# A change to a kernel

A Trainium2 kernel in Tile for eight cores. Each change is traced through the code before it is run; then its result is given, and at the end why.

## The kernel

This version passes the check below. Parts that the changes do not touch are left out, as marked.

~~~python
import math
from contextlib import ExitStack
import ml_dtypes
import numpy as np
import concourse.bass as bass
from concourse import mybir
BF = mybir.dt.bfloat16
F32 = mybir.dt.float32
U32 = mybir.dt.uint32
I32 = mybir.dt.int32
A = mybir.AluOpType
AF = mybir.ActivationFunctionType
AX = mybir.AxisListType
# ... lines 14 to 25 left out
def kernel(tc, ins, outs):
    nc = tc.nc
    out = outs[0]
    V, S, G, T, SP = nc.vector, nc.scalar, nc.gpsimd, nc.tensor, nc.sync
# ... lines 30 to 38 left out
    tie_r = np.stack([np.ones(2048), np.ones(2048), -(ids // 64) * 64 * eps, -(ids % 64) * eps])
    tie_l = np.zeros((8, 4, 256))
    for r in range(8):
        own = np.concatenate([ids[128 * r : 128 * r + 128], ids[1024 + 128 * r : 1152 + 128 * r]])
        tie_l[r] = np.stack([(own // 64) * 64 * eps, (own % 64) * eps, np.ones(256), np.ones(256)])
# ... lines 44 to 47 left out
    sb = es.enter_context(tc.sbuf_pool(name="sb", bufs=1))
    wk = es.enter_context(tc.sbuf_pool(name="wk", bufs=2))
    ps = es.enter_context(tc.psum_pool(name="ps", bufs=1))
    def t_(shape, dt, name):
        return sb.tile(shape, dt, name=name)
    def big(shape, dt=F32):
        return ps.tile(shape, dt, name="big", bufs=2)
    def sm(shape, dt=F32):
        return ps.tile(shape, dt, name="sm", bufs=4)
    pid = SP.partition_id()
    X = t_([128, 3, 128], BF, "X")
    V.memset(X[:, 2, :], 0.0)
# ... lines 60 to 64 left out
    for i in range(2):
        SP.dma_start(out=X[:, i, :], in_=xd[0, bass.ds(pid * 128 + 1024 * i, 128), :])
    SP.dma_start(out=X[0:1, 2, :], in_=xd[0, bass.ds((pid * 128 + 2047) % 2048, 1), :])
    SP.dma_start(out=X[1:2, 2, :], in_=xd[0, bass.ds(pid * 128 + 1023, 1), :])
# ... lines 69 to 71 left out
    G.dma_start(out=cols[:, 4:5], in_=ins["L0_attn_time_mix"][0, 0, :].rearrange("(p o) -> p o", o=1))
    G.dma_start(out=cols[:, 2:3], in_=ins["L0_attn_time_decay"][:, :])
    S.dma_start(out=WA[:, 0, :], in_=ins["L0_attn_Wk"][:, :])
    S.dma_start(out=WA[:, 1, :], in_=ins["L0_attn_Wv"][:, :])
    G.dma_start(out=WA[:, 2, :], in_=ins["L0_attn_Wr"][:, :])
    G.dma_start(out=WA[:, 3, :], in_=ins["L0_attn_Wo"][:, :])
    G.dma_start(out=cols[:, 3:4], in_=ins["L0_attn_time_first"][:, :])
# ... lines 79 to 82 left out
    V.memset(B1[:].bitcast(U32), 0)
# ... lines 84 to 106 left out
    SP.dma_start(out=WQ[0:8, 3, :], in_=ins["L1_ffn_router_w"][:, :])
    bqc = t_([128, 1], BF, "bqc")
    V.memset(bqc[:], 0.0)
    for g in range(4):
        SP.dma_start(
            out=bqc[32 * g : 32 * g + 8, :],
            in_=ins["L1_attn_bq"][8 * (g % 2) : 8 * (g % 2) + 8].rearrange("(p o) -> p o", o=1),
        )
    BV = t_([128, 16], BF, "BV")
    V.memset(BV[:], 0.0)
    SP.dma_start(out=BV[0:1, :], in_=ins["L1_attn_bv"][:].rearrange("(o e) -> o e", o=1))
    ones = t_([128, 256], BF, "ones")
    V.memset(ones[:], 1.0)
    ident = t_([128, 128], BF, "ident")
    G.affine_select(
        out=ident[:], in_=ones[:, 0:128], pattern=[[1, 128]], base=0, channel_multiplier=-1,
        compare_op=A.is_equal, fill=0.0,
    )
    jrow = t_([128, 128], F32, "jrow")
    G.iota(jrow[:], pattern=[[1, 128]], base=1, channel_multiplier=0, allow_small_or_imprecise_dtypes=True)
    ebase = t_([128, 2, 8], F32, "ebase")
# ... lines 128 to 133 stand in the diff
    scb = t_([128, 2, 128], BF, "scb")
    modT = t_([128, 12], F32, "modT")
    gaB = t_([128, 4, 128], F32, "gaB")
    gs = t_([128, 4, 128], F32, "gs")
    addc = t_([128, 6], F32, "addc")
    V.memset(addc[:], 0.0)
    V.memset(addc[:, 1:5:3], 1.0)
    def modulation(l):
        c_, o_ = cols[:, l : l + 1], sc_f[:, l : l + 1]
        if l == 0:
            S.activation(th[:], cols[:, 0:2], AF.Tanh, scale=0.5)
        V.scalar_tensor_tensor(out=sc[:, l : l + 1], in0=th[:, l : l + 1], scalar=1.0, in1=c_, op0=A.add, op1=A.mult)
        V.scalar_tensor_tensor(out=o_, in0=th[:, l : l + 1], scalar=1.0, in1=c_, op0=A.add, op1=A.mult)
        pm = sm([128, 6])
        for i in range(6):
            T.matmul(pm[:, i : i + 1], lhsT=wmod[:, l, i * 128 : (i + 1) * 128], rhs=sc[:, l : l + 1], start=True, stop=True)
        V.scalar_tensor_tensor(out=modT[:, 6 * l : 6 * l + 6], in0=pm[:], scalar=0.5, in1=addc[:], op0=A.mult, op1=A.add)
    def gates_pe(l):
        V.tensor_scalar(out=scb[:, l, :], in0=ones[:, 0:128], scalar1=sc_f[:, l : l + 1], scalar2=None, op0=A.mult)
        pg = sm([128, 2, 128])
        for i in range(2):
            T.matmul(pg[:, i, :], lhsT=scb[:, l, :], rhs=wmod[:, l, 256 + 384 * i : 384 + 384 * i], start=True, stop=True)
        return pg
    def gates(l, pg, i):
        v_, g_, o_ = pg[:, i, :], gs[:, 2 * l + i, :], gaB[:, 2 * l + i, :]
        V.tensor_scalar(out=g_, in0=v_, scalar1=0.0, scalar2=2.0, op0=A.is_ge, op1=A.mult)
        V.tensor_scalar(out=g_, in0=g_, scalar1=-1.0, scalar2=None, op0=A.add)
        V.scalar_tensor_tensor(out=o_, in0=v_, scalar=0.5, in1=g_, op0=A.mult, op1=A.mult)
        V.scalar_tensor_tensor(out=o_, in0=o_, scalar=0.25, in1=g_, op0=A.max, op1=A.mult)
# ... lines 163 to 173 left out
    def ln_stats(xt, n, act=False):
# ... lines 175 to 180 left out
        V.tensor_scalar(out=rs[:, 0:n], in0=mv[:, 0:n, 1], scalar1=1e-5, scalar2=None, op0=A.add)
# ... lines 182 to 184 left out
        else:
            G.tensor_tensor(out=rs[:, 0:n], in0=rs[:, 0:n], in1=nhalf[:, 0:n], op=A.pow)
# ... lines 187 to 191 left out
    def ln_T(xt, ci, si, out):
        xh = ln_stats(xt, 1)
        pt = sm([128, 128], BF)
        T.transpose(pt[:], xh[:, 0, :], ident[:])
        V.tensor_scalar(out=out, in0=pt[:], scalar1=modT[:, ci : ci + 1], scalar2=modT[:, si : si + 1],
                        op0=A.mult, op1=A.add)
    def warm(n):
        pd = big([128, 512])
        for _ in range(n):
# ... lines 201 to 207 left out
    pg0 = gates_pe(0)
# ... lines 209 to 212 left out
    def part(i0, i1, p):
        for i in range(i0, i1):
            V.bn_stats(out=st[0:p, i, :], in_=X[0:p, i, :])
            V.bn_aggr(out=mv[0:p, i, :], in_=st[0:p, i, :])
        V.tensor_scalar(out=rs[0:p, i0:i1], in0=mv[0:p, i0:i1, 1], scalar1=1e-5, scalar2=None, op0=A.add)
        S.activation(rs[0:p, i0:i1], rs[0:p, i0:i1], AF.Ln)
        S.activation(rs[0:p, i0:i1], rs[0:p, i0:i1], AF.Exp, scale=-0.5)
    def norm(i0, i1, p):
        for i in range(i0, i1):
            V.tensor_scalar(out=xh[0:p, i, :], in0=X[0:p, i, :], scalar1=mv[0:p, i, 0:1], scalar2=rs[0:p, i : i + 1],
                            op0=A.subtract, op1=A.mult)
    part(0, 2, 128)
    V.tensor_copy(out=mixc[:, 0:1], in_=cols[:, 4:5])
    V.tensor_scalar(out=mixc[:, 1:2], in0=cols[:, 4:5], scalar1=-1.0, scalar2=1.0, op0=A.mult, op1=A.add)
    part(2, 3, 2)
    S.activation(ntd[:], cols[:, 2:3], AF.Exp)
    V.tensor_scalar(out=ntd[:], in0=ntd[:], scalar1=-1.0, scalar2=None, op0=A.mult)
    pw = sm([128, 4, 128], BF)
    for i in range(4):
        T.transpose(pw[:, i, :], WA[:, i, :], ident[:])
# ... lines 233 to 239 left out
    pt = sm([128, 3, 128], BF)
    for i in range(2):
        T.transpose(pt[:, i, :], xh[:, i, :], ident[:])
    T.transpose(pt[:, 2, 0:2], xh[0:2, 2, :], ident[0:2, 0:2])
    hT = t_([128, 2, 129], BF, "hT0")
    V.tensor_scalar(out=hT[:, :, 1:129], in0=pt[:, 0:2, :], scalar1=modT[:, 1:2], scalar2=modT[:, 0:1],
                    op0=A.mult, op1=A.add)
    V.tensor_scalar(out=hT[:, :, 0], in0=pt[:, 2, 0:2], scalar1=modT[:, 1:2], scalar2=modT[:, 0:1],
                    op0=A.mult, op1=A.add)
    V.tensor_scalar(out=hT[:, 0, 0:1], in0=hT[:, 0, 0:1], scalar1=tab[:, 0:1], scalar2=None, op0=A.mult)
    kvr = []
    for i in range(3):
        p = sm([128, 2, 128])
        T.matmul(p[:], lhsT=WTm[:, 2 * i, :], rhs=hT[:, :, 1:129], start=True, stop=False)
        T.matmul(p[:], lhsT=WTm[:, 2 * i + 1, :], rhs=hT[:, :, 0:128], start=False, stop=True)
        kvr.append(p)
    warm(14)
    V.tensor_scalar(out=dcy[:, :, 1:129], in0=ones[:].rearrange("p (i f) -> p i f", i=2), scalar1=dec0[:, 1:2],
                    scalar2=None, op0=A.mult)
    gates(0, pg0, 0)
    kk = kkp[:, :, :, 1:129]
    S.activation(kk[:, 0], kvr[0][:], AF.Exp)
    V.tensor_scalar(out=kk[:, 0], in0=kk[:, 0], scalar1=E60, scalar2=None, op0=A.min)
    V.tensor_tensor(out=kk[:, 1], in0=kk[:, 0], in1=kvr[1][:], op=A.mult)
# ... lines 264 to 266 left out
        V.tensor_tensor_scan(out=inc[:, k].rearrange("p i f -> p (i f)"), data0=dcy[:].rearrange("p i f -> p (i f)"),
                             data1=kkp[:, k].rearrange("p i f -> p (i f)"), initial=0.0, op0=A.mult, op1=A.add)
    V.tensor_copy(out=esend[:], in_=inc[:, :, :, 128])
# ... lines 270 to 276 left out
    V.tensor_scalar(out=er[:], in0=er[:], scalar1=1e18, scalar2=1.0, op0=A.min, op1=A.add)
    loc = t_([128, 2, 2, 128], F32, "loc")
    for k in range(2):
        V.scalar_tensor_tensor(out=loc[:, k, :, :], in0=kk[:, k], scalar=uu[:, 0:1], in1=inc[:, k, :, 0:128],
                               op0=A.mult, op1=A.add)
    S.activation(er[:], er[:], AF.Ln)
    S.activation(er[:], er[:], AF.Exp, scale=-1.0)
    V.tensor_scalar(out=loc[:, 0, :, :], in0=loc[:, 0, :, :], scalar1=1e-9, scalar2=None, op0=A.add)
    decr = t_([128, 2, 128], F32, "decr")
    V.scalar_tensor_tensor(out=loc[:, 1, :, :], in0=loc[:, 1, :, :], scalar=1e-11, in1=er[:], op0=A.mult, op1=A.mult)
    V.scalar_tensor_tensor(out=decr[:], in0=dec0[:, 0:128].unsqueeze(1).to_broadcast([128, 2, 128]), scalar=1e-11,
                           in1=er[:], op0=A.mult, op1=A.mult)
    V.tensor_tensor(out=WoT[:], in0=pw[:, 3, :], in1=gaB[:, 0, :], op=A.mult)
    ev = t_([128, 2, 16], F32, "ev")
    V.tensor_copy(out=ev[:].rearrange("p k (i r) -> p k i r", i=2), in_=eall[:].rearrange("p r (k i) -> p k i r", k=2))
    cs = t_([128, 2, 16], F32, "cs")
    for k in range(2):
        V.tensor_tensor_scan(out=cs[:, k, :], data0=dec0[:, 128:129].to_broadcast([128, 16]), data1=ev[:, k, :],
                             initial=0.0, op0=A.mult, op1=A.add)
    cm = t_([128, 2, 2, 16], F32, "cm")
    V.tensor_tensor(out=cm[:], in0=cs[:].unsqueeze(2).to_broadcast([128, 2, 2, 16]),
                    in1=tab[:, 2:34].rearrange("p (i q) -> p i q", i=2).unsqueeze(1).to_broadcast([128, 2, 2, 16]), op=A.mult)
    car = t_([128, 2, 2], F32, "car")
    V.tensor_reduce(out=car[:], in_=cm[:], axis=AX.X, op=A.add)
# ... lines 301 to 303 left out
    po = sm([128, 2, 128])
    for i in range(2):
        V.scalar_tensor_tensor(out=den[:, i, :], in0=dec0[:, 0:128], scalar=car[:, 0, i : i + 1], in1=loc[:, 0, i, :],
                               op0=A.mult, op1=A.add)
# ... lines 308 to 310 left out
        V.scalar_tensor_tensor(out=num[:, i, :], in0=decr[:, i, :], scalar=car[:, 1, i : i + 1], in1=loc[:, 1, i, :],
                               op0=A.mult, op1=A.add)
    for i in range(2):
        V.tensor_tensor(out=rw[:, i, :], in0=num[:, i, :], in1=den[:, i, :], op=A.mult)
        T.matmul(po[:, i, :], lhsT=rw[:, i, :], rhs=WoT[:], start=True, stop=True)
    V.tensor_tensor(out=x1[:, 0, :], in0=po[:, 0, :], in1=X[:, 0, :], op=A.add)
    warm(14)
    x1_ins = V.tensor_tensor(out=x1[:, 1, :], in0=po[:, 1, :], in1=X[:, 1, :], op=A.add)
    WG = t_([128, 8, 512], BF, "WG")
    WU = t_([128, 8, 512], BF, "WU")
    WD = t_([128, 8, 4, 128], BF, "WD")
    V.tensor_copy(out=WG[:, 0, 0:1], in_=car[:, 0, 0:1])
    for a in range(0, 8, 4):
        SP.dma_start(out=WG[:, a : a + 4, :], in_=ins["L1_ffn_wg"][a : a + 4].rearrange("e d f -> d e f"))
        SP.dma_start(out=WU[:, a : a + 4, :], in_=ins["L1_ffn_wu"][a : a + 4].rearrange("e d f -> d e f"))
        SP.dma_start(
            out=WD[:, a : a + 4, :, :],
            in_=ins["L1_ffn_wd"][a : a + 4].rearrange("e (p c) d -> p e c d", c=4),
        )
    x2 = t_([128, 2, 128], F32, "x2")
    h2T = t_([128, 2, 128], BF, "h2T")
    xh = ln_stats(x1, 2, True)
    S.preload_act_table_set("gelu_and_others")
    pt = sm([128, 2, 128], BF)
    for t in range(2):
        T.transpose(pt[:, t, :], xh[:, t, :], ident[:])
    V.tensor_scalar(out=h2T[:], in0=pt[:], scalar1=modT[:, 4:5], scalar2=modT[:, 3:4], op0=A.mult, op1=A.add)
    acc = t_([128, 2, 128], F32, "acc")
# ... lines 339 to 374 stand in the diff
        py = sm([128, 128])
        for c in range(4):
            T.matmul(py[:], lhsT=gh[:, c, :], rhs=W2[:, e, c, :], start=(c == 0), stop=(c == 3))
        if e == 8:
            V.tensor_copy(out=acc[:, t, :], in_=py[:])
        else:
            V.scalar_tensor_tensor(out=acc[:, t, :], in0=py[:], scalar=gate[:, t, e : e + 1], in1=acc[:, t, :],
                                   op0=A.mult, op1=A.add)
    def l0_bias(t):
        pgt = sm([9, 128], BF)
        T.transpose(pgt[:], gateb[:, t, :], ident[:])
        gT = wk.tile([9, 128], BF, name="gT")
        V.tensor_copy(out=gT[:], in_=pgt[:])
        yield
        yield
        pb2 = sm([128, 128])
        T.matmul(pb2[:], lhsT=gT[:], rhs=B2[:], start=True, stop=True)
        V.tensor_tensor(out=acc[:, t, :], in0=pb2[:], in1=acc[:, t, :], op=A.add)
    HT = [t_([128, 8, 128], BF, f"HT{t}") for t in range(2)]
    h3T = t_([128, 2, 128], BF, "h3T")
    def l0_tail(t):
        V.tensor_tensor(out=acc[:, t, :], in0=acc[:, t, :], in1=gaB[:, 1, :], op=A.mult)
        V.tensor_tensor(out=x2[:, t, :], in0=acc[:, t, :], in1=x1[:, t, :], op=A.add)
        n = ln_part(x2[:, t, :])
        yield
        yield
        ln_norm(x2[:, t, :], n)
        yield
        pt = sm([128, 128], BF)
        T.transpose(pt[:], n[2][:], ident[:])
        V.tensor_scalar(out=h3T[:, t, :], in0=pt[:], scalar1=modT[:, 7:8], scalar2=modT[:, 6:7], op0=A.mult, op1=A.add)
        with tc.collective(replica_groups=ALL, shared_outs=[HT[t][:]], sems=1) as cc:
            n_inc = cc.remote_dma_broadcast_einops(HT[t][:], h3T[:, t, :], remote_sem=cc.sems[0], repeat="R p f -> S p R f")
            cc.wait_inc(cc.sems[0], n_inc, acquire=[HT[t][:]])
    def ln_part(x):
        st = wk.tile([128, 6], F32, name="lst")
        mv = wk.tile([128, 2], F32, name="lmv")
        rs = wk.tile([128, 1], F32, name="lrs")
        V.bn_stats(out=st[:], in_=x)
        V.bn_aggr(out=mv[:], in_=st[:])
        V.tensor_scalar(out=rs[:], in0=mv[:, 1:2], scalar1=1e-5, scalar2=None, op0=A.add)
        G.tensor_tensor(out=rs[:], in0=rs[:], in1=nhalf[:, 0:1], op=A.pow)
        return mv, rs, wk.tile([128, 128], BF, name="lxh")
    def ln_norm(x, n):
        V.tensor_scalar(out=n[2][:], in0=x, scalar1=n[0][:, 0:1], scalar2=n[1][:, 0:1], op0=A.subtract, op1=A.mult)
    def then(*gens):
        for g in gens:
            yield from g
    def step(side, n=1):
        for _ in range(n):
            next(side, None)
# ... lines 426 to 460 stand in the diff
        pg1 = gates_pe(1)
        yield
        gates(1, pg1, 0)
        yield
        gates(1, pg1, 1)
        V.tensor_scalar(out=gaBb[:], in0=gaB[:, 3, :], scalar1=1.0, scalar2=None, op0=A.mult)
        yield
        pq = sm([128, 4, 16], BF)
        for i in range(3):
            T.transpose(pq[:, i, :], WQ[:, i, :], ident[0:16, 0:16])
        T.transpose(pq[:, 3, 0:8], WQ[0:8, 3, :], ident[0:8, 0:8])
        for i in range(2):
            V.tensor_copy(
                out=stk[:, i, :].rearrange("p (a h x) -> p a h x", a=2, h=2)[:, :, :, 0:8],
                in_=pq[:, i, :].rearrange("p (h d) -> p h d", h=2).unsqueeze(1).to_broadcast([128, 2, 2, 8]),
            )
        V.tensor_copy(out=wvT[:], in_=pq[:, 2, :])
        V.tensor_copy(out=rwT[:], in_=pq[:, 3, 0:8])
        yield
        for g in range(4):
            V.tensor_scalar(out=kz[:, g : g + 1], in0=iop[:], scalar1=float(32 * g + 8), scalar2=None, op0=A.is_equal)
        V.tensor_reduce(out=kone[:], in_=kz[:], axis=AX.X, op=A.add)
        yield
        V.tensor_scalar(out=sel[:, 0:1], in0=iop[:], scalar1=7.5, scalar2=None, op0=A.is_lt)
        V.tensor_scalar(out=sel_f[:, 0:1], in0=iop[:], scalar1=31.5, scalar2=None, op0=A.is_gt)
# ... lines 486 to 491 stand in the diff
    NLB = 64
    Qs = t_([128, 2048], BF, "Qs")
    Qm = t_([128, 2048], BF, "Qm")
# ... lines 495 to 527 stand in the diff
            if g == 0:
                lb = sm([128, 128])
                T.matmul(lb[:], lhsT=Qs[rg : rg + 8, 0:128], rhs=Ks[rg : rg + 8, 0:128], start=True, stop=False)
                T.matmul(lb[:], lhsT=ident[:], rhs=tri[:], start=False, stop=True)
                V.tensor_reduce(out=LB[:, 0:1, h], in_=lb[:], axis=AX.X, op=A.max)
            j0 = 1 if g == 0 else 0
            lb = sm([128, 4, NLB])
            for j in range(j0, 4):
                i = 4 * g + j
                T.matmul(lb[:, j, :], lhsT=Qs[rg : rg + 8, 128 * i : 128 * i + 128],
                         rhs=Ks[rg : rg + 8, 0:NLB], start=True, stop=True)
            V.tensor_reduce(out=LB[:, 4 * g + j0 : 4 * g + 4, h], in_=lb[:, j0:4, :], axis=AX.X, op=A.max)
# ... lines 540 to 590 stand in the diff
        V.tensor_scalar(out=up[:, 0:n, :], in0=LB[:, 8 * t + j0 : 8 * t + 8, :], scalar1=WINDOW, scalar2=0.0,
# ... lines 592 to 611 stand in the diff
            nch = i // 4 + 1
# ... lines 613 to 619 stand in the diff
                             rhs=Ks[32 * h : 32 * h + 8, 512 * ch : 512 * ch + w], start=True, stop=not last)
                    if last:
                        T.matmul(s1[:, w - 128 : w], lhsT=ident[:], rhs=tri[:], start=False, stop=True)
                    V.tensor_reduce(out=pmx[:, h, ch : ch + 1], in_=s1[:, 0:w], axis=AX.X, op=A.max)
# ... lines 624 to 631 stand in the diff
        for h in range(2):
            rg = 32 * (2 * (j % 2) + h)
            T.matmul(st_[:, h, q0:512], lhsT=Ks[rg : rg + 9, 128 * j : 128 * j + 128],
                     rhs=Qm[rg : rg + 9, 512 * g + q0 : 512 * g + 512], start=True, stop=not diag)
# ... lines 636 to 642 stand in the diff
        for qt in range(max(0, j - 4 * g), 4):
            for h in range(2):
                T.matmul(po_[:, qt, h, :], lhsT=pT[:, h, 128 * qt : 128 * qt + 128], rhs=Vs[:, j, h, :],
                         start=(j == 0 and qt == 0 and h == 0), stop=(j == 4 * g + 3 and h == 1))
        if j == 4 * g + 3:
            rl = wk.tile([128, 4, 2, 1], F32, name="rl")
# ... lines 649 to 671 stand in the diff
                AT[t][:], att[:, 8 * t : 8 * t + 8, :], remote_sem=cc.sems[0], rearrange="R p S f -> S p R f")
            cc.wait_inc(cc.sems[0], n_inc, acquire=[AT[t][:]])
    x3 = t_([128, 2, 128], F32, "x3")
    h4T = t_([128, 2, 128], BF, "h4T")
# ... lines 676 to 683 stand in the diff
        n = ln_part(x3[:, t, :])
        yield
        yield
        ln_norm(x3[:, t, :], n)
        yield
        pt = sm([128, 128], BF)
        T.transpose(pt[:], n[2][:], ident[:])
        V.tensor_scalar(out=h4T[:, t, :], in0=pt[:], scalar1=modT[:, 10:11], scalar2=modT[:, 9:10], op0=A.mult, op1=A.add)
        yield
    def router(t):
        pl = sm([128, 8])
        T.matmul(pl[:], lhsT=h4T[:, t, :], rhs=rwT[:], start=True, stop=True)
        m4 = wk.tile([128, 8], F32, name="m4")
        ee = wk.tile([128, 8], F32, name="ee")
        s2 = wk.tile([128, 1], F32, name="s2")
        z4 = wk.tile([128, 1], F32, name="z4")
        wq = wk.tile([128, 2], F32, name="wq")
        rr = wk.tile([128, 2, 2], F32, name="rr")
        P3 = wk.tile([128, 2, 3], BF, name="P3")
        W3 = wk.tile([128, 2, 3, 8], BF, name="W3")
        V.max(out=m4[:], in_=pl[:])
        V.tensor_scalar(out=ee[:], in0=m4[:], scalar1=m4[:, 0:1], scalar2=None, op0=A.subtract)
        G.tensor_tensor(out=ee[:], in0=ebase[:, 0, :], in1=ee[:], op=A.pow)
        for s in range(2):
            V.tensor_scalar(out=oh[:, t, s, :], in0=pl[:], scalar1=m4[:, s : s + 1], scalar2=None, op0=A.is_equal)
        V.tensor_copy(out=ohb[:, t, :, 0:24].rearrange("p s (a b) -> p s a b", a=3),
                      in_=oh[:, t, :, :].unsqueeze(2).to_broadcast([128, 2, 3, 8]))
        yield
        yield
        V.tensor_reduce(out=z4[:], in_=ee[:], axis=AX.X, op=A.add)
        V.tensor_tensor(out=s2[:], in0=ee[:, 0:1], in1=ee[:, 1:2], op=A.add)
        V.scalar_tensor_tensor(out=s2[:], in0=z4[:], scalar=1e-6, in1=s2[:], op0=A.mult, op1=A.add)
        V.reciprocal(out=s2[:], in_=s2[:])
        V.tensor_scalar(out=ws[:, t, :], in0=ee[:, 0:2], scalar1=s2[:, 0:1], scalar2=None, op0=A.mult)
        V.tensor_scalar(out=wq[:], in0=ws[:, t, :], scalar1=1.0, scalar2=-1.0, op0=A.add, op1=A.add)
        V.tensor_copy(out=P3[:, :, 0], in_=wq[:])
        V.tensor_tensor(out=rr[:, 0, :], in0=wq[:], in1=P3[:, :, 0], op=A.subtract)
        V.tensor_copy(out=P3[:, :, 1], in_=rr[:, 0, :])
        V.tensor_tensor(out=P3[:, :, 2], in0=rr[:, 0, :], in1=P3[:, :, 1], op=A.subtract)
        V.tensor_tensor(out=W3[:], in0=oh[:, t, :, :].unsqueeze(2).to_broadcast([128, 2, 3, 8]),
                        in1=P3[:].unsqueeze(3).to_broadcast([128, 2, 3, 8]), op=A.mult)
        V.tensor_tensor(out=W3[:, 0], in0=W3[:, 0], in1=W3[:, 1], op=A.add)
        yield
        yield
        pwt = sm([24, 128], BF)
        T.transpose(pwt[:], W3[:, 0].rearrange("p a b -> p (a b)"), ident[:])
        wsnd = wk.tile([24, 128], BF, name="wsnd")
        V.tensor_copy(out=wsnd[:], in_=pwt[:])
        with tc.collective(replica_groups=ALL, shared_outs=[RW[t][0:24]], sems=1) as cc:
            n_inc = cc.remote_dma_broadcast_einops(RW[t][0:24], wsnd[:], remote_sem=cc.sems[0], repeat="R p f -> S p R f")
            cc.wait_inc(cc.sems[0], n_inc, acquire=[RW[t][0:24]])
        V.tensor_scalar(out=ohb[:, t, :, 32:35], in0=P3[:], scalar1=-1.0, scalar2=None, op0=A.mult)
        yield
        poh = sm([35, 2, 128], BF)
        for s in range(2):
            T.transpose(poh[:, s, :], ohb[:, t, s, 0:35], ident[:])
        V.tensor_copy(out=ohT[0:35, t, :, :], in_=poh[:])
        yield
    hh = t_([128, 8, 2, 4, 128], BF, "hh")
    def scale_wd():
        for e in range(8):
            V.tensor_tensor(out=WD[:, e], in0=WD[:, e], in1=gaBb[:].unsqueeze(1).to_broadcast([128, 4, 128]), op=A.mult)
            yield
    def l1_up(t, e):
        pg = sm([128, 4, 128])
        for c in range(4):
            T.matmul(pg[:, c, :], lhsT=WG[:, e, c::4], rhs=h4T[:, t, :], start=True, stop=True)
        sg = wk.tile([128, 4, 128], BF, name="sg", bufs=4)
        S.activation(sg[:], pg[:], AF.Silu)
        pu = sm([128, 4, 128])
# ... lines 754 to 757 left out
        else:
            ub = wk.tile([128, 4, 128], BF, name="ub16", bufs=4)
            S.activation(ub[:], pu[:], AF.Copy)
            V.tensor_tensor(out=hh[:, e, t, :, :], in0=ub[:], in1=sg[:], op=A.mult)
# ... lines 762 to 766 left out
    def rank(i, h):
        for s in range(2):
            for c in range(2):
                pr = sm([128, 512])
                T.matmul(pr[:], lhsT=ohT[:, i, s, :],
                         rhs=RW[h][:].rearrange("p r f -> p (r f)")[:, 512 * c : 512 * c + 512], start=True, stop=True)
                if h == 1 and c == 0:
                    jk = wk.tile([128, 512], BF, name="jka")
                    S.activation(jk[:], pr[:], AF.Sign, accum_out=cnt[:, i, s, 3:4])
                else:
                    k = c if h == 0 else 2
                    jk = wk.tile([128, 512], BF, name="jkv")
                    V.scalar_tensor_tensor(out=jk[:], in0=pr[:], scalar=0.0, in1=ones[:, 0:1].to_broadcast([128, 512]),
                                           op0=A.is_gt, op1=A.mult, accum_out=cnt[:, i, s, k : k + 1])
                yield
# ... lines 782 to 788 left out
    def keep(t):
        V.tensor_reduce(out=c4[:, t], in_=cnt[:, t, :, 0:3], axis=AX.X, op=A.add)
        V.scalar_tensor_tensor(out=rk[:, t, :], in0=c4[:, t, :], scalar=2.0, in1=cnt[:, t, :, 3], op0=A.mult, op1=A.add)
        V.scalar_tensor_tensor(out=rk[:, t, :], in0=rk[:, t, :], scalar=127.5, in1=ws[:, t, :], op0=A.is_lt, op1=A.mult)
    def slots(t, yy):
        for s in range(2):
            for e in range(8):
                if e == 0:
                    V.tensor_scalar(out=sl_[:, s, :], in0=yy[:, e, :], scalar1=oh[:, t, s, e : e + 1], scalar2=None, op0=A.mult)
                else:
                    V.scalar_tensor_tensor(out=sl_[:, s, :], in0=yy[:, e, :], scalar=oh[:, t, s, e : e + 1], in1=sl_[:, s, :],
                                           op0=A.mult, op1=A.add)
                if e % 4 == 3:
                    yield
    def finish_half(t):
        with tc.collective(replica_groups=ALL, shared_outs=[YA[t][:]], sems=1) as cc:
            n_inc = cc.remote_dma_broadcast_einops(YA[t][:], y[:, t, :], remote_sem=cc.sems[0], repeat="R p f -> S p R f")
            cc.wait_inc(cc.sems[0], n_inc, acquire=[YA[t][:]])
        (SP, S)[t].dma_start(out=ov[:, t], in_=YA[t][:])
    for t in range(2):
# ... lines 809 to 853 stand in the diff
        if e > 3:
            l1_down(0, e - 4, yy0)
    en = enter_moe(1)
    for e in range(4, 8):
        step(en)
        l1_down(0, e, yy0)
    drain(en)
    rt = router(1)
    yy1 = big([128, 8, 128])
    for e in range(8):
        step(rt)
        l1_up(1, e)
        if e > 1:
            l1_down(1, e - 2, yy1)
    drain(rt)
    for e in range(6, 8):
        l1_down(1, e, yy1)
    drain(rank(1, 0))
    drain(slots(0, yy0))
    drain(rank(0, 1))
    drain(rank(1, 1))
    keep(0)
    V.scalar_tensor_tensor(out=ac[:, 0, :], in0=sl_[:, 0, :], scalar=rk[:, 0, 0:1], in1=x3[:, 0, :], op0=A.mult, op1=A.add)
    V.scalar_tensor_tensor(out=y[:, 0, :], in0=sl_[:, 1, :], scalar=rk[:, 0, 1:2], in1=ac[:, 0, :], op0=A.mult, op1=A.add)
    finish_half(0)
    keep(1)
    V.tensor_scalar(out=gw[:, 1, :], in0=oh[:, 1, 0, :], scalar1=rk[:, 1, 0:1], scalar2=None, op0=A.mult)
    V.scalar_tensor_tensor(out=gw[:, 1, :], in0=oh[:, 1, 1, :], scalar=rk[:, 1, 1:2], in1=gw[:, 1, :], op0=A.mult, op1=A.add)
    for e in range(8):
        V.scalar_tensor_tensor(out=(y if e == 7 else ac)[:, 1, :], in0=yy1[:, e, :], scalar=gw[:, 1, e : e + 1],
                               in1=(ac if e else x3)[:, 1, :], op0=A.mult, op1=A.add)
# ... lines 885 to 887 left out
~~~

## The check

Each version is built for the chip and then run in the instruction-level simulator with its race detector on. The run must end, and the outputs must be finite and agree with the reference within bounds. A version can fail by a data race, a semaphore race, a deadlock, NaN or inf, wrong values, a read of memory that it has not written, or a refusal by the build. The simulator fills memory that was never written with NaN and refuses most reads of bytes that still belong to an earlier tile. Tile gives a tile its slot at its first write; tiles of one tag take their slots in the order in which the code first writes them, while other ready work may be reordered; a deadlock over slots is found when the kernel is built.

## Change 1, to the kernel above

~~~diff
--- before.py
+++ after.py
@@ -128,6 +128,37 @@
     V.memset(ebase[:], math.e)
     nhalf = t_([128, 3], F32, "nhalf")
     V.memset(nhalf[:], -0.5)
+    ohb = t_([128, 2, 2, 39], BF, "ohb")
+    RW = [t_([39, 8, 128], BF, f"RW{t}") for t in range(2)]
+    gaBb = t_([128, 128], BF, "gaBb")
+    stk = t_([128, 2, 128], BF, "stk")
+    wvT = t_([128, 16], BF, "wvT")
+    rwT = t_([128, 8], BF, "rwT")
+    iop = t_([128, 1], F32, "iop")
+    kz = t_([128, 4], F32, "kz")
+    kone = t_([128, 1], F32, "kone")
+    sel = t_([128, 2], BF, "sel")
+    sel_f = t_([128, 2], F32, "sel_f")
+    selb = t_([128, 2, 128], BF, "selb")
+    zt = t_([128, 128], BF, "zt")
+    tri = t_([128, 128], BF, "tri")
+    triT = t_([128, 128], BF, "triT")
+    Mp = t_([128, 16, 128], BF, "Mp")
+    Vs = t_([128, 16, 2, 9], BF, "Vs")
+    bqc_f = t_([128, 1], F32, "bqc_f")
+    G.memset(stk[:], 0.0)
+    G.iota(iop[:], pattern=[[0, 1]], base=0, channel_multiplier=1, allow_small_or_imprecise_dtypes=True)
+    G.memset(zt[:], 0.0)
+    G.affine_select(out=tri[:], in_=zt[:], pattern=[[-1, 128]], base=0, channel_multiplier=1,
+                    compare_op=A.is_ge, fill=-1e30)
+    G.affine_select(out=triT[:], in_=zt[:], pattern=[[1, 128]], base=0, channel_multiplier=-1,
+                    compare_op=A.is_ge, fill=-1e30)
+    G.memset(Mp[:].bitcast(U32), 0)
+    G.memset(Vs[:, :, :, 8:9], 1.0)
+    G.memset(ohb[:], 0.0)
+    for t in range(2):
+        G.memset(RW[t][32:35, :, :], 1.0)
+        G.memset(RW[t][0:32, :, :], 0.0)
     sc_f = t_([128, 2], F32, "sc_f")
     th = t_([128, 2], F32, "th")
     sc = t_([128, 2], BF, "sc")
@@ -339,36 +370,33 @@
     gate = t_([128, 2, 9], F32, "gate")
     V.memset(gate[:, :, 8:9], 1.0)
     gateb = t_([128, 2, 9], BF, "gateb")
-    def l0_gate():
+    lg = t_([128, 2, 8], F32, "lg")
+    m8 = t_([128, 2, 8], F32, "m8")
+    msk = t_([128, 2, 8], F32, "msk")
+    zz = t_([128, 2], F32, "zz")
+    def l0_logits():
         pl = sm([128, 2, 8])
         for t in range(2):
             T.matmul(pl[:, t, :], lhsT=h2T[:, t, :], rhs=Wg[:], start=True, stop=False)
             T.matmul(pl[:, t, :], lhsT=ones[:, 0:128], rhs=BG[:], start=False, stop=True)
-        lg = wk.tile([128, 2, 8], F32, name="lg")
-        m8 = wk.tile([128, 2, 8], F32, name="m8")
-        msk = wk.tile([128, 2, 8], F32, name="msk")
-        zz = wk.tile([128, 2], F32, name="zz")
         V.tensor_copy(out=lg[:], in_=pl[:])
         for t in range(2):
             V.max(out=m8[:, t, :], in_=lg[:, t, :])
             V.tensor_scalar(out=msk[:, t, :], in0=lg[:, t, :], scalar1=m8[:, t, 1:2], scalar2=None, op0=A.is_ge)
             V.tensor_scalar(out=lg[:, t, :], in0=lg[:, t, :], scalar1=m8[:, t, 0:1], scalar2=None, op0=A.subtract)
             G.tensor_tensor(out=lg[:, t, :], in0=ebase[:, 0, :], in1=lg[:, t, :], op=A.pow)
-        yield
-        yield
-        for t in range(2):
-            V.tensor_reduce(out=zz[:, t : t + 1], in_=lg[:, t, :], axis=AX.X, op=A.add)
-            V.reciprocal(out=zz[:, t : t + 1], in_=zz[:, t : t + 1])
-            V.scalar_tensor_tensor(out=gate[:, t, 0:8], in0=lg[:, t, :], scalar=zz[:, t : t + 1], in1=msk[:, t, :],
-                                   op0=A.mult, op1=A.mult)
-        V.tensor_copy(out=gateb[:], in_=gate[:])
-        gates(0, pg0, 1)
+    def l0_gate(t):
+        V.tensor_reduce(out=zz[:, t : t + 1], in_=lg[:, t, :], axis=AX.X, op=A.add)
+        V.reciprocal(out=zz[:, t : t + 1], in_=zz[:, t : t + 1])
+        V.scalar_tensor_tensor(out=gate[:, t, 0:8], in0=lg[:, t, :], scalar=zz[:, t : t + 1], in1=msk[:, t, :],
+                               op0=A.mult, op1=A.mult)
+        V.tensor_copy(out=gateb[:, t, :], in_=gate[:, t, :])
     def l0_up(t, e):
-        ph = big([128, 4, 128])
+        ph = (sm if e % 3 == 2 else big)([128, 4, 128])
         for c in range(4):
             T.matmul(ph[:, c, :], lhsT=W1[:, e, c::4], rhs=h2T[:, t, :], start=True, stop=False)
             T.matmul(ph[:, c, :], lhsT=B1[:, e, c::4], rhs=ones[:, 0:128], start=False, stop=True)
-        gh = wk.tile([128, 4, 128], BF, name="gh", bufs=4)
+        gh = wk.tile([128, 4, 128], BF, name="gh", bufs=7)
         S.activation(gh[:], ph[:], AF.Gelu)
         return gh
     def l0_down(t, e, gh):
@@ -426,35 +454,6 @@
     def drain(side):
         for _ in side:
             pass
-    gaBb = t_([128, 128], BF, "gaBb")
-    stk = t_([128, 2, 128], BF, "stk")
-    wvT = t_([128, 16], BF, "wvT")
-    rwT = t_([128, 8], BF, "rwT")
-    iop = t_([128, 1], F32, "iop")
-    kz = t_([128, 4], F32, "kz")
-    kone = t_([128, 1], F32, "kone")
-    sel = t_([128, 2], BF, "sel")
-    sel_f = t_([128, 2], F32, "sel_f")
-    zt = t_([128, 128], BF, "zt")
-    tri = t_([128, 128], BF, "tri")
-    triT = t_([128, 128], BF, "triT")
-    Mp = t_([128, 16, 128], BF, "Mp")
-    Vs = t_([128, 16, 2, 9], BF, "Vs")
-    bqc_f = t_([128, 1], F32, "bqc_f")
-    def pool_consts():
-        G.memset(stk[:], 0.0)
-        G.iota(iop[:], pattern=[[0, 1]], base=0, channel_multiplier=1, allow_small_or_imprecise_dtypes=True)
-        G.memset(zt[:], 0.0)
-        G.affine_select(out=tri[:], in_=zt[:], pattern=[[-1, 128]], base=0, channel_multiplier=1,
-                        compare_op=A.is_ge, fill=-1e30)
-        G.affine_select(out=triT[:], in_=zt[:], pattern=[[1, 128]], base=0, channel_multiplier=-1,
-                        compare_op=A.is_ge, fill=-1e30)
-        G.memset(Mp[:].bitcast(U32), 0)
-        G.memset(Vs[:, :, :, 8:9], 1.0)
-        G.memset(ohb[:], 0.0)
-        for t in range(2):
-            G.memset(RW[t][32:35, :, :], 1.0)
-            G.memset(RW[t][0:32, :, :], 0.0)
     def prep():
         modulation(1)
         yield
@@ -486,6 +485,7 @@
         V.tensor_scalar(out=sel_f[:, 1:2], in0=iop[:], scalar1=39.5, scalar2=None, op0=A.is_lt)
         V.tensor_tensor(out=sel[:, 1:2], in0=sel_f[:, 0:1], in1=sel_f[:, 1:2], op=A.mult)
         V.tensor_copy(out=bqc_f[:], in_=bqc[:])
+        V.tensor_copy(out=selb[:], in_=sel[:].unsqueeze(2).to_broadcast([128, 2, 128]))
     RS8 = 1.0 / math.sqrt(8.0)
     SHIFT = 72.0 / RS8
     WINDOW = 148.0 / RS8
@@ -495,33 +495,33 @@
     Ks = t_([128, 2048], BF, "Ks")
     sqr = t_([128, 2, 1024], BF, "sqr")
     LB = t_([128, 16, 2], F32, "LB")
-    kmx = t_([128, 2, 2], F32, "kmx")
+    kmx = t_([128, 2, 4], F32, "kmx")
     att = t_([128, 16, 16], F32, "att")
     AT = [t_([128, 8, 16], F32, f"AT{t}") for t in range(2)]
     def put_m(src, i0, n):
         for h in range(2):
             V.tensor_copy(out=Mp[:, i0 : i0 + n, 8 + 32 * h :: 64],
                           in_=src[:, :, h : h + 1].to_broadcast([128, n, 2]))
-    def add_m(g):
-        pmt = sm([128, 512], BF)
+    def add_m(g, pmt=None):
+        if pmt is None:
+            pmt = sm([128, 512], BF)
         for j in range(4):
             T.transpose(pmt[:, 128 * j : 128 * j + 128], Mp[:, 4 * g + j, :], ident[:])
         sl = slice(512 * g, 512 * g + 512)
         V.tensor_tensor(out=Qm[:, sl], in0=pmt[:], in1=Qs[:, sl], op=A.add)
-    def kq(g, act):
-        src = HT[g // 2][:].rearrange("p r f -> p (r f)")[:, 512 * (g % 2) : 512 * (g % 2) + 512]
+    def proj(g, w):
+        pk_ = sm([128, 512])
+        T.matmul(pk_[:], lhsT=stk[:, w, :],
+                 rhs=HT[g // 2][:].rearrange("p r f -> p (r f)")[:, 512 * (g % 2) : 512 * (g % 2) + 512], start=True, stop=True)
+        return pk_
+    def put_k(g, pk_, act=False):
         sl = slice(512 * g, 512 * g + 512)
-        pk_ = sm([128, 512])
-        T.matmul(pk_[:], lhsT=stk[:, 1, :], rhs=src, start=True, stop=True)
         if act:
             S.activation(Ks[:, sl], pk_[:], AF.Identity, bias=kone[:, 0:1])
         else:
             V.tensor_scalar(out=Ks[:, sl], in0=pk_[:], scalar1=kone[:, 0:1], scalar2=None, op0=A.add)
-            yield
-        pq_ = sm([128, 512])
-        T.matmul(pq_[:], lhsT=stk[:, 0, :], rhs=src, start=True, stop=True)
-        V.tensor_scalar(out=Qs[:, sl], in0=pq_[:], scalar1=bqc_f[:, 0:1], scalar2=None, op0=A.add)
-        yield
+    def put_q(g, pq_):
+        V.tensor_scalar(out=Qs[:, 512 * g : 512 * g + 512], in0=pq_[:], scalar1=bqc_f[:, 0:1], scalar2=None, op0=A.add)
     def shift(g):
         for h in range(2):
             rg = 32 * h
@@ -540,51 +540,34 @@
         nm = wk.tile([128, 4, 2], F32, name="nm")
         V.tensor_scalar(out=nm[:], in0=LB[:, 4 * g : 4 * g + 4, :], scalar1=-1.0, scalar2=-SHIFT, op0=A.mult, op1=A.add)
         put_m(nm, 4 * g, 4)
-        yield
-        yield
-        add_m(g)
-        yield
     def values(t):
         pv_ = sm([128, 8, 16])
         for j in range(8):
             T.matmul(pv_[:, j, :], lhsT=HT[t][:, j, :], rhs=wvT[:], start=True, stop=False)
             T.matmul(pv_[:, j, :], lhsT=ones[:, 0:128], rhs=BV[:], start=False, stop=True)
         V.tensor_copy(out=Vs[:, 8 * t : 8 * t + 8, :, 0:8], in_=pv_[:].rearrange("p j (h d) -> p j h d", h=2))
-        yield
     fl = [t_([1, 1], I32, f"fl{t}") for t in range(2)]
-    def check(t):
-        sl = slice(1024 * t, 1024 * t + 1024)
-        V.tensor_tensor(out=sqr[:, 0, :], in0=Ks[:, sl], in1=Ks[:, sl], op=A.mult)
-        yield
-        V.tensor_tensor(out=sqr[:, 1, :], in0=Qs[:, sl], in1=Qs[:, sl], op=A.mult)
-        yield
-        yield
-        pn = sm([128, 2, 8, 2])
-        for w in range(2):
-            for j in range(8):
-                T.matmul(pn[:, w, j, :], lhsT=sqr[:, w, 128 * j : 128 * j + 128], rhs=sel[:], start=True, stop=True)
-        km = wk.tile([128, 2], BF, name="km")
-        qn = wk.tile([128, 8, 2], F32, name="qn")
-        V.tensor_reduce(out=kmx[:, t, :], in_=pn[:, 0, :, :].rearrange("p j h -> p h j"), axis=AX.X, op=A.max)
-        if t == 1:
-            V.tensor_tensor(out=kmx[:, 1, :], in0=kmx[:, 0, :], in1=kmx[:, 1, :], op=A.max)
-        V.tensor_scalar(out=km[:], in0=kmx[:, t, :], scalar1=1.03, scalar2=None, op0=A.mult)
-        V.tensor_copy(out=qn[:], in_=pn[:, 1])
-        yield
-        yield
-        pkm = sm([2, 128], BF)
-        T.transpose(pkm[:], km[:], ident[:])
-        kr = wk.tile([2, 1], F32, name="kr")
-        V.tensor_reduce(out=kr[:], in_=pkm[:], axis=AX.X, op=A.max)
-        dg = wk.tile([2, 2], BF, name="dg")
-        V.tensor_scalar(out=dg[:], in0=ident[0:2, 0:2], scalar1=kr[:, 0:1], scalar2=None, op0=A.mult)
-        yield
-        yield
-        pkb = sm([128, 2])
-        T.matmul(pkb[:], lhsT=ones[0:2, 0:128], rhs=dg[:], start=True, stop=True)
+    qn = t_([128, 2, 8, 2], F32, "qn")
+    def squares(g):
+        sl = slice(512 * g, 512 * g + 512)
+        o = slice(512 * (g % 2), 512 * (g % 2) + 512)
+        V.tensor_tensor(out=sqr[:, 0, o], in0=Ks[:, sl], in1=Ks[:, sl], op=A.mult)
+        V.tensor_tensor(out=sqr[:, 1, o], in0=Qs[:, sl], in1=Qs[:, sl], op=A.mult)
+    def k_norms(t, gg):
+        for h in range(2):
+            kn = sm([128, 512])
+            T.matmul(kn[:], lhsT=selb[:, h, :], rhs=sqr[:, 0, 512 * gg : 512 * gg + 512], start=True, stop=True)
+            V.tensor_reduce(out=kmx[:, h, 2 * t + gg : 2 * t + gg + 1], in_=kn[:], axis=AX.X, op=A.max)
+    def q_norms(t):
+        pn = sm([128, 8, 2])
+        for j in range(8):
+            T.matmul(pn[:, j, :], lhsT=sqr[:, 1, 128 * j : 128 * j + 128], rhs=sel[:], start=True, stop=True)
+        V.tensor_copy(out=qn[:, t], in_=pn[:])
+    bsb = [t_([128, 1], BF, f"bsb{t}") for t in range(2)]
+    def compare(t):
         kb = wk.tile([128, 2], F32, name="kb")
-        V.tensor_copy(out=kb[:], in_=pkb[:])
-        yield
+        V.tensor_reduce(out=kb[:], in_=kmx[:, :, 0 : 2 * t + 2], axis=AX.X, op=A.max)
+        V.tensor_scalar(out=kb[:], in0=kb[:], scalar1=1.03, scalar2=None, op0=A.mult)
         j0 = 1 - t
         n = 8 - j0
         up = wk.tile([128, 8, 2], F32, name="up")
@@ -592,20 +575,17 @@
                         op0=A.add, op1=A.max)
         V.tensor_tensor(out=up[:, 0:n, :], in0=up[:, 0:n, :], in1=up[:, 0:n, :], op=A.mult)
         ub = wk.tile([128, 8, 2], F32, name="ub")
-        V.tensor_tensor(out=ub[:, 0:n, :], in0=qn[:, j0:8, :], in1=kb[:].unsqueeze(1).to_broadcast([128, n, 2]), op=A.mult)
+        V.tensor_tensor(out=ub[:, 0:n, :], in0=qn[:, t, j0:8, :], in1=kb[:].unsqueeze(1).to_broadcast([128, n, 2]), op=A.mult)
         bad = wk.tile([128, 8, 2], F32, name="bad")
         V.tensor_tensor(out=bad[:, 0:n, :], in0=ub[:, 0:n, :], in1=up[:, 0:n, :], op=A.is_gt)
         bs = wk.tile([128, 1], F32, name="bs")
         V.tensor_reduce(out=bs[:], in_=bad[:, 0:n, :], axis=AX.XY, op=A.add)
-        bsb = wk.tile([128, 1], BF, name="bsb")
-        V.tensor_copy(out=bsb[:], in_=bs[:])
-        yield
-        yield
+        V.tensor_copy(out=bsb[t][:], in_=bs[:])
+    def flag(t):
         pbs = sm([1, 1])
-        T.matmul(pbs[:], lhsT=bsb[:], rhs=ones[:, 0:1], start=True, stop=True)
+        T.matmul(pbs[:], lhsT=bsb[t][:], rhs=ones[:, 0:1], start=True, stop=True)
         V.tensor_copy(out=fl[t][:], in_=pbs[:])
-        yield
-    def true_max(g):
+    def true_max(g, s1):
         tm = wk.tile([128, 4, 2], F32, name="tm")
         for j in range(4):
             i = 4 * g + j
@@ -613,7 +593,6 @@
             pmx = wk.tile([128, 2, 4], F32, name="pmx")
             for h in range(2):
                 for ch in range(nch):
-                    s1 = sm([128, 512])
                     w = min(512, 128 * (i + 1) - 512 * ch)
                     last = ch == nch - 1
                     T.matmul(s1[:, 0:w], lhsT=Qs[32 * h : 32 * h + 8, 128 * i : 128 * i + 128],
@@ -624,8 +603,8 @@
             V.tensor_reduce(out=tm[:, j, :], in_=pmx[:, :, 0:nch], axis=AX.X, op=A.max)
         V.tensor_scalar(out=tm[:], in0=tm[:], scalar1=-1.0, scalar2=None, op0=A.mult)
         put_m(tm, 4 * g, 4)
-        add_m(g)
-    def scores(g, j):
+        add_m(g, s1[:, 0:256].bitcast(BF))
+    def scores(g, j, pt="pT"):
         q0 = max(0, j - 4 * g) * 128
         diag = j >= 4 * g
         st_ = big([128, 2, 512])
@@ -636,7 +615,7 @@
         if diag:
             for h in range(2):
                 T.matmul(st_[:, h, q0 : q0 + 128], lhsT=ident[:], rhs=triT[:], start=False, stop=True)
-        pT = wk.tile([128, 2, 512], BF, name="pT", bufs=4)
+        pT = wk.tile([128, 2, 512], BF, name=pt, bufs=4)
         S.activation(pT[:, :, q0:512], st_[:, :, q0:512], AF.Exp, scale=RS8)
         return pT
     def weigh(g, j, pT, po_):
@@ -649,23 +628,25 @@
             V.reciprocal(out=rl[:], in_=po_[:, :, :, 8:9])
             V.tensor_tensor(out=att[:, 4 * g : 4 * g + 4, :].rearrange("p q (h d) -> p q h d", h=2),
                             in0=po_[:, :, :, 0:8], in1=rl[:].to_broadcast([128, 4, 2, 8]), op=A.mult)
-    def attend(groups):
+    def attend(groups, acc=None):
         pend = []
         for g in groups:
-            po_ = sm([128, 4, 2, 9])
+            po_ = acc if acc is not None else sm([128, 4, 2, 9])
             for j in range(4 * g + 4):
-                pend.append((g, j, scores(g, j), po_))
+                pend.append((g, j, scores(g, j, "pT" if acc is None else "pTr"), po_))
                 if len(pend) > 2:
                     weigh(*pend.pop(0))
-                yield
+                yield g, j
         for p in pend:
             weigh(*p)
     def redo(t):
         rv = nc.values_load(fl[t][0:1, 0:1], engines=[ET.PE, ET.DVE, ET.Activation], min_val=0, max_val=4096)
         with tc.If(rv > 0):
+            s1 = sm([128, 512])
+            po_ = sm([128, 4, 2, 9])
             for g in (2 * t, 2 * t + 1):
-                true_max(g)
-                drain(attend([g]))
+                true_max(g, s1)
+                drain(attend([g], po_))
     def exchange_att(t):
         with tc.collective(replica_groups=ALL, shared_outs=[AT[t][:]], sems=1) as cc:
             n_inc = cc.remote_dma_broadcast_einops(
@@ -676,8 +657,6 @@
     oh = t_([128, 2, 2, 8], F32, "oh")
     ws = t_([128, 2, 2], F32, "ws")
     ohT = t_([39, 2, 2, 128], BF, "ohT")
-    ohb = t_([128, 2, 2, 39], BF, "ohb")
-    RW = [t_([39, 8, 128], BF, f"RW{t}") for t in range(2)]
     def enter_moe(t):
         V.tensor_tensor(out=x3[:, t, :], in0=AT[t][:].rearrange("p r f -> p (r f)"), in1=gaB[:, 2, :], op=A.mult)
         V.tensor_tensor(out=x3[:, t, :], in0=x3[:, t, :], in1=x2[:, t, :], op=A.add)
@@ -809,45 +788,94 @@
         SP.dma_start(out=RW[t][35:39, :, :], in_=tie_r_d[:, 1024 * t : 1024 * t + 1024].rearrange("p (r f) -> p r f", r=8))
     SP.dma_start(out=ohT[35:39, :, 0, :], in_=tie_l_d[bass.ds(pid * 4, 4), :].rearrange("p (t f) -> p t f", t=2))
     SP.dma_start(out=ohT[35:39, :, 1, :], in_=tie_l_d[bass.ds(pid * 4, 4), :].rearrange("p (t f) -> p t f", t=2))
-    side = then(l0_gate(), l0_bias(0), prep())
-    prev = None
+    side = then(prep())
+    pend = []
     for n, (t, e) in enumerate([(t, e) for t in range(2) for e in (8, 0, 1, 2, 3, 4, 5, 6, 7)]):
-        gh = l0_up(t, e)
-        step(side, 1 if n < 3 else 2)
-        if prev:
-            l0_down(*prev)
-        prev = (t, e, gh)
-        if n == 0:
-            pool_consts()
+        pend.append((t, e, l0_up(t, e)))
+        if n == 1:
+            l0_logits()
+        if n == 4:
+            l0_gate(0)
+            gates(0, pg0, 1)
+        if n == 6:
+            l0_gate(1)
+        if 4 < n < 9:
+            step(side)
         if n == 9:
             drain(side)
-            side = then(l0_tail(0), l0_bias(1))
+        if n >= 4 or n == 2:
+            l0_down(*pend.pop(0))
+        if n > 4 and len(pend) > 2:
+            l0_down(*pend.pop(0))
+        if n == 8:
+            b0 = l0_bias(0)
+            step(b0)
+        if n == 10:
+            drain(b0)
+            side = l0_tail(0)
+        if n > 11:
             step(side)
-    l0_down(*prev)
+        if n == 14:
+            b1 = l0_bias(1)
+            step(b1)
+        if n == 16:
+            drain(b1)
+    for p in pend:
+        l0_down(*p)
     drain(side)
     tail1 = l0_tail(1)
     step(tail1)
-    drain(kq(0, True))
+    put_k(0, proj(0, 1), True)
+    put_q(0, proj(0, 0))
     step(tail1, 2)
-    sh = shift(0)
-    step(sh)
+    put_k(1, proj(1, 1), True)
+    pq1 = proj(1, 0)
     drain(tail1)
     S.preload_act_table_set("exp_and_others")
-    drain(values(0))
-    drain(sh)
-    def run(gen, side, per):
-        for _ in gen:
-            step(side, per)
-        drain(side)
-    run(attend([0]), then(kq(1, False), shift(1)), 2)
-    run(attend([1]), then(check(0), kq(2, False), shift(2), values(1)), 3)
-    redo(0)
-    exchange_att(0)
-    run(attend([2]), then(kq(3, False), shift(3), check(1)), 2)
-    run(attend([3]), then(enter_moe(0), router(0), scale_wd(), rank(0, 0)), 2)
+    shift(0)
+    put_q(1, pq1)
+    values(0)
+    add_m(0)
+    shift(1)
+    en0 = enter_moe(0)
+    rt0 = router(0)
+    wd = scale_wd()
+    plan = {
+        (0, 1): lambda: add_m(1),
+        (1, 0): lambda: squares(0),
+        (1, 1): lambda: squares(1),
+        (1, 2): lambda: (k_norms(0, 0), put_k(2, proj(2, 1))),
+        (1, 3): lambda: (put_q(2, proj(2, 0)), k_norms(0, 1)),
+        (1, 4): lambda: q_norms(0),
+        (1, 5): lambda: shift(2),
+        (1, 6): lambda: (values(1), compare(0)),
+        (1, 7): lambda: add_m(2),
+        (2, 1): lambda: flag(0),
+        (2, 2): lambda: put_k(3, proj(3, 1)),
+        (2, 3): lambda: (redo(0), exchange_att(0)),
+        (2, 4): lambda: (put_q(3, proj(3, 0)), squares(2)),
+        (2, 6): lambda: shift(3),
+        (2, 7): lambda: (squares(3), k_norms(1, 0)),
+        (2, 8): lambda: add_m(3),
+        (2, 10): lambda: (k_norms(1, 1), q_norms(1)),
+        (3, 0): lambda: compare(1),
+        (3, 2): lambda: flag(1),
+        (3, 3): lambda: step(en0),
+        (3, 5): lambda: step(en0, 2),
+        (3, 7): lambda: step(en0),
+        (3, 8): lambda: step(rt0),
+        (3, 10): lambda: step(rt0, 2),
+        (3, 12): lambda: drain(rt0),
+    }
+    for at in attend([0, 1, 2, 3]):
+        plan.get(at, lambda: None)()
+        if at[0] == 2:
+            step(wd)
+    drain(rank(0, 0))
     redo(1)
     exchange_att(1)
     S.preload_act_table_set("silu_and_others")
+    drain(wd)
     yy0 = big([128, 8, 128])
     for e in range(8):
         l1_up(0, e)
~~~

### Trace

1. Hunks in order.
- Constants: `ohb`, `RW`, `stk`, `tri`, `Mp`, `Vs` and others are declared early. The body of `pool_consts` becomes straight GpSimd code, and `selb` is new.
- L0 gate: split into `l0_logits` and `l0_gate(t)`, with `lg`, `m8`, `msk`, `zz` moved to `sb`. `l0_up` takes an `sm` bank when `e % 3 == 2`, and `gh` goes from 4 to 7 slots.
- The old declarations and `pool_consts` go. `prep` also writes `selb`.
- Attention: `kq` becomes `proj`/`put_k`/`put_q`, and `shift` and `values` lose their yields. `check` becomes `squares`, `k_norms`, `q_norms`, `compare`, `flag`. `kmx` is `[128,2,4]`, and `qn` and `bsb` are per half.
- Redo: `true_max(g, s1)`, `add_m(g, pmt)`, tag `pTr`, and one `s1` and one `po_` per If.
- Driver: a new L0 loop, and one `attend([0, 1, 2, 3])` with a `plan` dictionary.

2. Moved constants. Is anything read before its writer, or written under another name? `affine_select` reads `zt` after `G.memset(zt[:], 0.0)`. `iop` is read in `prep` after its iota. `RW[t][0:32]` is zeroed well before the router's exchange, and `RW[t][35:39]` is filled by the SP DMA on other partitions. `bqc_f` is still copied in `prep`. The memset at partition 32 is unchanged code. Nothing reads early.

3. Did a yield survive in a function now called plainly, so that its call would do nothing? The `shift` body between the two hunks (`lb` matmuls and `LB` reduces) has none, and the hunk deletes its last three. `values`, `compare`, `flag`, `l0_logits` and `l0_gate` have none either. `l0_bias` and `l0_tail` are still generators and are stepped or drained.

4. L0 loop by hand, item index n.
- n=0: `(0,8)` queued. n=1: `(0,0)` queued, then logits. n=2: pop `(0,8)`, which writes `acc[:, 0]` by copy. n=3: no pop, three held.
- n=4: `l0_gate(0)` and `gates(0, pg0, 1)`, then pop `(0,0)`, whose `gate[:, 0, 0]` now exists.
- n=5: four held, two popped. n=6 to 8: one pop each, seven popped in all.
- n=9: eight popped. n=10: the ninth, `(0,7)`, pops before `drain(b0)`.
- `l0_tail(0)` starts at n=12, so `acc[:, 0]` is complete.
- Half 1: `(1,8)` is index 9 and pops at n=11. `l0_gate(1)` ran at n=6, before `(1,0)` pops. `drain(b1)` at n=16 adds onto an `acc[:, 1]` that exists. The rest pops before `l0_tail(1)`.

The order of the additions changes only rounding.

5. Can the L0 slots deadlock? A `ph` in `sm` is freed by its Gelu, which needs a `gh` slot. A `gh` slot is freed by `l0_down`, which needs an `sm` slot. At most four `gh` are live against seven slots, so no Gelu waits on a later `l0_down`. `pg0` holds one of four `sm` banks until n=4, and its last reader needs only `pg0` and `gs`/`gaB`. `pg1` lives from n=6 to n=8, likewise. `sm` keeps three banks for short tiles, so no cycle forms.

6. Does `prep` finish in time? Steps at n=5 to 8 give modulation, `gates_pe(1)`, gate 0, gate 1 with `gaBb`. `drain(side)` at n=9 does `stk`, `wvT`, `kone`, `sel`, `selb`. The first user of `stk`, `proj(0, 1)`, comes after the loop, as does `modT[:, 7:8]` in the tail's last segment.

7. Before attention. `pq1 = proj(1, 0)` stays live over `drain(tail1)` and `shift(0)`. Could those four `lb` tiles starve? Three other banks serve them. `add_m(0)` follows `shift(0)`, which wrote `Mp`; `shift(1)` follows `put_q(1, pq1)`. Closed.

8. The plan against its readers. Each plan entry runs after `scores` of its own key.
- Group 1: `add_m(1)` at (0,1), before `scores(1,0)`.
- Group 2: `put_k` (1,2), `put_q` (1,3), `shift` (1,5), `values(1)` (1,6), `add_m` (1,7). `scores(2,0)` comes next, and block 8 is first scored at (2,8).
- Group 3: `put_k` (2,2), `put_q` (2,4), `shift` (2,6), `add_m` (2,8), used from (3,0).

All keys exist, as group g runs j to 4g+3.

9. Norm check.
- `sqr` halves: `squares(0)` and `squares(1)` fill both, and `k_norms(0,0)`, `k_norms(0,1)`, `q_norms(0)` end at (1,4). `squares(2)` overwrites at (2,4), `squares(3)` at (2,7), and `q_norms(1)` reads at (2,10).
- `selb[:, h, :]` as lhsT gives every output partition the sum over head h's eight rows, so the max over 512 keys is already on all partitions and the old transpose and broadcast are not needed. The row of ones at 8 is outside `sel`.
- `compare(0)` reads `kmx` columns 0 and 1, both written; `compare(1)` at (3,0) reads all four.
- Shapes: `qn[:, t, j0:8, :]` is `[128, n, 2]`, matching `up`.
- Does the 1.03 margin survive? It is applied in `kb`, in fp32.

10. Redo in the middle of group 2. `pend` keeps two entries, so (2,0) weighs (1,6), (2,1) weighs (1,7) and closes `att` for group 1. (2,2) and (2,3) weigh (2,0) and (2,1), so group 2's `po_` is open at `redo(0)`. Inside the If, `s1` and the new `po_` make three live `sm` tiles of four; `big` is freed by its Exp. The two waiting `pT` tiles keep their own tag because redo uses `pTr`.

Does the second `start=True` in redo wipe group 2's partial sum? The Trainium skill's PSUM page says the clearing covers only the bank written, and two live tiles here are whole separate banks. Reuse of `po_` by the second redo group begins after `att` has read it, a dependency Tile tracks. `s1[:, 0:256].bitcast(BF)` is 1 KiB, 512 bf16 columns, which four transposes fill at 128 each. `Qm` and `Mp` rewritten by `redo(0)` are groups 0 and 1, already consumed.

11. Exchanges and MoE. Collective order is HT0, HT1, AT0, RW0, AT1, as before. `en0` has four yields: (3,3) one, (3,5) two, (3,7) the fourth, which writes `h4T` before `router(0)` at (3,8). `drain(rt0)` at (3,12) precedes `rank(0, 0)`. `scale_wd` gets twelve steps in group 2, enough for its eight experts, and is drained before `l1_down`.

12. Space: `gh` adds 3 KiB, `pTr` 8 KiB, `selb` 0.5 KiB per partition. The total cannot be formed with lines left out; the large printed tiles leave ample apparent room. PSUM: `big` 2 × 2 banks and `sm` 4 make eight, unchanged. Operands: `selb` and `sqr` are both bf16, and each new DVE read takes one PSUM input.

13. Weighing: no fault was found. The riskiest new access is `redo(0)` using PSUM and `att` while group 2 accumulates; the pop of (1,7) at (2,1), the separate `pTr` tag and the single `s1`/`po_` pair close it. What remains uncertain is the unseen SBUF total and slot handling around the If. The forecast is that the version passes.

Verdict before the run: it passes the check (chance of passing: 78 in 100).

### Result

The version passed the check.

## Why change 1 passed

A near version deadlocked:

~~~text
concourse.bass_interp.DeadlockException: Deadlock detected!
Tile sm_1271 (needed by I-1268, BassTileConditionalBlock from kernel.py::644) is waiting for a slot of tag 'sm' (without tag= or offset=, a tile's tag is its name) of pool 'ps' (bufs=4); only 1 of that tag's slots is held (by sm_1201), but this control-flow block can't start until as many are free as its body uses.
If the tiles on a line above must be live at the same time, raise bufs= for their tag or give some of them another tag.
Core 0, ins I-1551, InstRemoteDMABroadcastHostgenTriggerAnt from kernel.py::650 deadlocked waiting for instruction I-1548, InstTensorTensor from kernel.py::629 to complete in instruction I-1551
[cut]
~~~

From that version to this one:

~~~diff
--- before.py
+++ after.py
@@ -503,6 +503,7 @@
             V.tensor_copy(out=Mp[:, i0 : i0 + n, 8 + 32 * h :: 64],
                           in_=src[:, :, h : h + 1].to_broadcast([128, n, 2]))
-    def add_m(g):
-        pmt = sm([128, 512], BF)
+    def add_m(g, pmt=None):
+        if pmt is None:
+            pmt = sm([128, 512], BF)
         for j in range(4):
             T.transpose(pmt[:, 128 * j : 128 * j + 128], Mp[:, 4 * g + j, :], ident[:])
@@ -585,5 +586,5 @@
         T.matmul(pbs[:], lhsT=bsb[t][:], rhs=ones[:, 0:1], start=True, stop=True)
         V.tensor_copy(out=fl[t][:], in_=pbs[:])
-    def true_max(g):
+    def true_max(g, s1):
         tm = wk.tile([128, 4, 2], F32, name="tm")
         for j in range(4):
@@ -593,5 +594,4 @@
             for h in range(2):
                 for ch in range(nch):
-                    s1 = sm([128, 512])
                     w = min(512, 128 * (i + 1) - 512 * ch)
                     last = ch == nch - 1
@@ -604,6 +604,6 @@
         V.tensor_scalar(out=tm[:], in0=tm[:], scalar1=-1.0, scalar2=None, op0=A.mult)
         put_m(tm, 4 * g, 4)
-        add_m(g)
-    def scores(g, j):
+        add_m(g, s1[:, 0:256].bitcast(BF))
+    def scores(g, j, pt="pT"):
         q0 = max(0, j - 4 * g) * 128
         diag = j >= 4 * g
@@ -616,5 +616,5 @@
             for h in range(2):
                 T.matmul(st_[:, h, q0 : q0 + 128], lhsT=ident[:], rhs=triT[:], start=False, stop=True)
-        pT = wk.tile([128, 2, 512], BF, name="pT", bufs=7)
+        pT = wk.tile([128, 2, 512], BF, name=pt, bufs=4)
         S.activation(pT[:, :, q0:512], st_[:, :, q0:512], AF.Exp, scale=RS8)
         return pT
@@ -629,10 +629,10 @@
             V.tensor_tensor(out=att[:, 4 * g : 4 * g + 4, :].rearrange("p q (h d) -> p q h d", h=2),
                             in0=po_[:, :, :, 0:8], in1=rl[:].to_broadcast([128, 4, 2, 8]), op=A.mult)
-    def attend(groups):
+    def attend(groups, acc=None):
         pend = []
         for g in groups:
-            po_ = sm([128, 4, 2, 9])
+            po_ = acc if acc is not None else sm([128, 4, 2, 9])
             for j in range(4 * g + 4):
-                pend.append((g, j, scores(g, j), po_))
+                pend.append((g, j, scores(g, j, "pT" if acc is None else "pTr"), po_))
                 if len(pend) > 2:
                     weigh(*pend.pop(0))
@@ -643,7 +643,9 @@
         rv = nc.values_load(fl[t][0:1, 0:1], engines=[ET.PE, ET.DVE, ET.Activation], min_val=0, max_val=4096)
         with tc.If(rv > 0):
+            s1 = sm([128, 512])
+            po_ = sm([128, 4, 2, 9])
             for g in (2 * t, 2 * t + 1):
-                true_max(g)
-                drain(attend([g]))
+                true_max(g, s1)
+                drain(attend([g], po_))
     def exchange_att(t):
         with tc.collective(replica_groups=ALL, shared_outs=[AT[t][:]], sems=1) as cc:
~~~

The easiest place to break was `redo(0)` at `(2, 3)`. By then `weigh` has taken `(2, 0)` and `(2, 1)`, so group 2's `po_` is open in one of four `sm` slots until its last `weigh`, after the If.

The message gives the deciding rule: a control-flow block "can't start until as many are free as its body uses". In the near version `true_max` took `s1 = sm([128, 512])` per chunk, `add_m` took its own `pmt`, and `attend` its own `po_`. One slot was held, by `sm_1201` (likely group 2's `po_`). Three free slots were not enough, so the body counted for all four. The block waited for a slot that only later work could free, and the broadcast waited behind I-1548, likely the `att` product.

This version takes `s1` and `po_` once inside the If, passes `s1[:, 0:256].bitcast(BF)` as `pmt` and hands `po_` to `attend`. The body uses two slots, and three are free. The `pTr` tag likewise likely keeps the body's count apart from the `pT` tiles still waiting; no message shows that pair.

The kernel before the change also took `s1` inside the loop. There `run(attend([1]), ...)` finished before `redo(0)`, so no accumulator was open across the If.

On a chip. No chip run of this version is shown, and a pass in the simulator leaves that open.

The trace in hindsight. The forecast was right. Step 10 decided it: it found group 2's `po_` open at `redo(0)` and counted "three live `sm` tiles of four". One clause of step 6 is false: `l0_tail(0)` has three yields and is stepped from n=12, so its last segment reads `modT[:, 7:8]` at n=15, inside the loop and not after it; `modulation(1)` is stepped at n=5, so the order still holds. Its count was of tiles live at once; the block demands every slot its body uses before it starts. The trace did not state that rule, and left "slot handling around the If" open in step 13. A live count alone would not separate the near version from this one.

Step 12 rested on a guess, "ample apparent room", with lines left out. The pass settles that the SBUF total fits and that the If gets its slots.

To carry over. When a conditional block is moved to where an accumulator is still open, add the slots its whole body uses per tag to those held across it and compare with `bufs`; tiles made in a loop inside the body can make it ask for every slot.
